# A change to a kernel

A Trainium2 kernel in Tile for eight cores. Each change is traced through the code before it is run; then its result is given, and at the end why.

## The inputs

From the reference program:

~~~python
kernel_name = 'mk_macaron_d1_jaxref_r8_0dc3fc'
~~~

The reference program's inputs, by name, type and shape, before any split over the cores:

~~~text
L0_attn_hidden_states: bfloat16 [16, 256, 128]
L0_attn_Wq: bfloat16 [128, 128]
L0_attn_Wk: bfloat16 [128, 128]
L0_attn_Wv: bfloat16 [128, 128]
L0_attn_Wo: bfloat16 [128, 128]
L0_ffn_gate_w: bfloat16 [8, 128]
L0_ffn_expert_bias: bfloat16 [8]
L0_ffn_w1: bfloat16 [8, 128, 352]
L0_ffn_w2: bfloat16 [8, 352, 128]
L0_ffn_w3: bfloat16 [8, 128, 352]
~~~

## The kernel

This version passes the check below.

~~~python
import numpy as np
import concourse.tile as tile
import concourse.bass as bass
from concourse import mybir
from concourse.masks import make_identity
BF = mybir.dt.bfloat16
F32 = mybir.dt.float32
I32 = mybir.dt.int32
ACTF = mybir.ActivationFunctionType
ALU = mybir.AluOpType
AX = mybir.AxisListType
ET = mybir.EngineType
NE, D, HID = 8, 128, 352
KC = (128, 128, 96)
EPS = 1e-5
LNEXP = "natural_log_exp_and_others"
def input_shard_spec():
    return {"L0_attn_hidden_states": (("core_a", "core_b", "hbm"), None, None)}
def constants():
    t = np.zeros((128, 30), np.float32)
    for p in range(128):
        t[p, (p % 32) // 8] = 1.0
        t[p, 4:12] = np.arange(8) - 100
        t[p, 12:20] = 8.0 ** np.arange(8)
        t[p, 20] = p if p < 8 else 0
        for e in range(8):
            t[p, 21 + e] = 1.0 if p < e else (-100.0 if p == e else 0.0)
        t[p, 29] = 1.0
    return t
def drive(main, side, every=1):
    for _ in main:
        for _ in range(every):
            next(side, None)
    for _ in side:
        pass
def kernel(tc, ins, outs):
    nc = tc.nc
    x_d = ins["L0_attn_hidden_states"]
    out = outs[0]
    V, S, G, T = nc.vector, nc.scalar, nc.gpsimd, nc.tensor
    tab_d = nc.inline_tensor(constants(), name="ctab")
    with tc.sbuf_pool(name="const", bufs=1) as cp, tc.sbuf_pool(name="work", bufs=1) as wp, \
            tc.psum_pool(name="ps", bufs=1, reuse_waits="tile") as pp_, \
            tc.manual_schedule(engines={ET.PE, ET.DVE, ET.Activation}):
        nbufs = {"S": 3, "a": 2, "m": 1, "o": 1, "y": 1}
        turn = [0]
        def bank(shape, dt, tags):
            turn[0] += 1
            tag = tags[turn[0] % len(tags)]
            return pp_.tile(shape, dt, name="ps_" + tag, tag=tag, bufs=nbufs[tag])
        S.preload_act_table_set(LNEXP)
        xb = cp.tile([128, 4, D], BF, name="xb")
        nc.sync.dma_start(out=xb[:].rearrange("p (b c) d -> p b c d", b=2),
                          in_=x_d.rearrange("b (p c) d -> p b c d", c=2))
        gate = cp.tile([8, D], BF, name="gate")
        nc.scalar.dma_start(out=gate[:], in_=ins["L0_ffn_gate_w"][:, :])
        tab = cp.tile([128, 30], F32, name="tab")
        nc.scalar.dma_start(out=tab[:], in_=tab_d[:, :])
        bias = cp.tile([128, NE], BF, name="bias")
        nc.scalar.dma_start(out=bias[:], in_=ins["L0_ffn_expert_bias"].rearrange("(o e) -> o e", o=1).to_broadcast([128, NE]))
        w1 = cp.tile([128, NE, HID], BF, name="w1")
        w3 = cp.tile([128, NE, HID], BF, name="w3")
        w2 = cp.tile([128, NE, 3, D], BF, name="w2")
        for lo, hi_ in ((0, 4), (4, 8)):
            for t, nm in ((w1, "L0_ffn_w1"), (w3, "L0_ffn_w3")):
                nc.sync.dma_start(out=t[:, lo:hi_, :], in_=ins[nm][lo:hi_, :, :].rearrange("e d h -> d e h"))
            nc.sync.dma_start(out=w2[:, lo:hi_, 0:2, :],
                              in_=ins["L0_ffn_w2"][lo:hi_, 0:256, :].rearrange("e (p k) d -> p e k d", k=2))
            nc.sync.dma_start(out=w2[0:96, lo:hi_, 2, :],
                              in_=ins["L0_ffn_w2"][lo:hi_, 256:352, :].rearrange("e p d -> p e d"))
        wqkvo = cp.tile([128, 4, D], BF, name="wqkvo")
        for i, nm in enumerate(("Wq", "Wk", "Wv", "Wo")):
            nc.sync.dma_start(out=wqkvo[:, i, :], in_=ins["L0_attn_" + nm][:, :])
        ident = cp.tile([128, 128], BF, name="ident")
        make_identity(nc, ident[:])
        epst = cp.tile([128, 1], F32, name="epst")
        G.memset(epst[:], EPS)
        cb = cp.tile([128, 30], BF, name="cb")
        G.tensor_copy(cb[:], tab[:])
        hmask = tab[:, 0:4]
        iota = tab[:, 4:12]
        pow8 = tab[:, 12:20]
        ecol = cb[:, 20:21]
        tri = cb[:, 21:29]
        ones = cb[:, 29:30]
        Pm, us, w8, sT = [], [], [], []
        for b in range(2):
            for lst, n, nm in ((Pm, 8, "Pm"), (us, 1, "us"), (w8, 1, "w8"), (sT, 256, "sT")):
                t = cp.tile([128, n], BF, name="%s%d" % (nm, b))
                G.memset(t[:], 0.0)
                lst.append(t)
        vaug = [cp.tile([128, 2, 16, 9], BF, name="vaug%d" % b) for b in range(2)]
        for b in range(2):
            G.memset(vaug[b][:, :, :, 8:9], 1.0)
        gT = cp.tile([128, 2, NE], BF, name="gT")
        wT = cp.tile([128, 4, D], BF, name="wT")
        hiT = [wp.tile([128, 256], BF, name="hiT%d" % b) for b in range(2)]
        hbs = [[wp.tile([128, 256], BF, name="hb%d%d" % (b, k)) for k in range(3)] for b in range(2)]
        xss = [[wp.tile([128, 256], BF, name="xs%d%d" % (b, i)) for i in range(2)] for b in range(2)]
        x1 = [wp.tile([128, 2, D], F32, name="x1_%d" % b) for b in range(2)]
        x2 = [wp.tile([128, 2, D], F32, name="x2_%d" % b) for b in range(2)]
        kT = [wp.tile([128, 256], BF, name="kT%d" % b) for b in range(2)]
        qm = [wp.tile([128, 4, 256], BF, name="qm%d" % b) for b in range(2)]
        mine = [wp.tile([128, 2, D], BF, name="mine%d" % b) for b in range(2)]
        ofin = [None, None]
        def copy(eng):
            return S.copy if eng is S else eng.tensor_copy
        def rsqrt(var, n, tag):
            v = wp.tile([128, n], F32, name="nv", tag=tag + "nv")
            y = wp.tile([128, n], F32, name="ny", tag=tag + "ny")
            t = wp.tile([128, n], F32, name="nt", tag=tag + "nt")
            G.tensor_scalar(v[:], var, EPS, None, op0=ALU.add)
            G.tensor_scalar(y[:].bitcast(I32), v[:].bitcast(I32), -0.5, 1597463007.0, op0=ALU.mult, op1=ALU.add)
            for _ in range(3):
                G.tensor_tensor(t[:], y[:], y[:], op=ALU.mult)
                G.tensor_tensor(t[:], t[:], v[:], op=ALU.mult)
                G.tensor_scalar(t[:], t[:], -0.5, 1.5, op0=ALU.mult, op1=ALU.add)
                G.tensor_tensor(y[:], y[:], t[:], op=ALU.mult)
            return y
        def rsqrt_act(var, n, tag):
            r = wp.tile([128, n], F32, name="rstd", tag=tag + "rs")
            S.activation(r[:], var, ACTF.Ln, bias=epst[:])
            S.activation(r[:], r[:], ACTF.Exp, scale=-0.5)
            return r
        def ln_stats(x, n, tag):
            st = wp.tile([128, n, 6], F32, name="st", tag=tag + "st")
            mv = wp.tile([128, n, 2], F32, name="mv", tag=tag + "mv")
            for c in range(n):
                V.bn_stats(st[:, c, :], x[:, c, :])
            for c in range(n):
                V.bn_aggr(mv[:, c, :], st[:, c, :])
            return mv
        def gate_prep(tags):
            gs = cp.tile([8, 1], F32, name="gs")
            V.tensor_reduce(gs[:], gate[:], axis=AX.X, op=ALU.add)
            V.tensor_scalar(gs[:], gs[:], 1.0 / D, None, op0=ALU.mult)
            gh = cp.tile([8, 2, D], BF, name="gh")
            V.tensor_scalar(gh[:, 0, :], gate[:], gs[:], None, op0=ALU.subtract)
            V.scalar_tensor_tensor(gh[:, 1, :], gate[:], gs[:], gh[:, 0, :], op0=ALU.subtract, op1=ALU.subtract)
            pg = bank([128, 2, NE], BF, tags)
            for i in range(2):
                T.transpose(pg[:, i, :], gh[:, i, :], ident[0:8, 0:8])
            V.tensor_copy(gT[:], pg[:])
        def router(x, bs, exact, key, tags, ev, res, lazy):
            n = 2 * len(bs)
            c_ = range(n)
            def bc(t):
                return t.unsqueeze(2).to_broadcast([128, n, NE])
            def transposes(srcs, dst):
                pt = bank([128, len(srcs) * 128], BF, tags)
                for i, s in enumerate(srcs):
                    T.transpose(pt[:, i * 128:(i + 1) * 128], s, ident[:])
                copy(ev)(dst, pt[:])
            xT = wp.tile([128, 512], BF, name="xT", tag=key + "xT")
            if exact:
                transposes([x[:, c, :] for c in c_], xT[:])
                mv = ln_stats(x, n, key)
                gate_prep(tags)
            else:
                yield
                xh = wp.tile([128, n, D], BF, name="xh", tag=key + "xh")
                xl = wp.tile([128, n, D], BF, name="xl", tag=key + "xl")
                V.tensor_copy(xh[:], x[:])
                V.tensor_tensor(xl[:], x[:], xh[:], op=ALU.subtract)
                yield
                mv = ln_stats(x, n, key)
                yield
            rstd = rsqrt(mv[:, :, 1], n, key) if lazy else rsqrt_act(mv[:, :, 1], n, key)
            if not exact:
                transposes([xh[:, c, :] for c in c_] + [xl[:, c, :] for c in c_], xT[:])
            yield
            lg = bank([128, n, NE], F32, tags)
            terms = [(0, 0), (0, 1)] + ([] if exact else [(n, 0)])
            for c in c_:
                for i, (off, j) in enumerate(terms):
                    T.matmul(lg[:, c, :], lhsT=xT[:, (c + off) * 128:(c + off + 1) * 128], rhs=gT[:, j, :],
                             start=i == 0, stop=i == len(terms) - 1)
            m = wp.tile([128, n], F32, name="m", tag=key + "m")
            V.tensor_reduce(m[:], lg[:], axis=AX.X, op=ALU.max)
            ez = wp.tile([128, n, NE], F32, name="ez", tag=key + "ez")
            z = wp.tile([128, n, NE], F32, name="z", tag=key + "z")
            V.tensor_tensor(z[:], lg[:], bc(m[:]), op=ALU.subtract)
            V.tensor_tensor(z[:], z[:], bc(rstd[:]), op=ALU.mult)
            hi = wp.tile([128, n, D], BF, name="hi", tag=key + "hi")
            for c in c_:
                V.tensor_scalar(hi[:, c, :], x[:, c, :], mv[:, c, 0:1], None, op0=ALU.subtract)
            yield
            S.activation(ez[:], z[:], ACTF.Exp)
            if key != "r0":
                S.preload_act_table(ACTF.Silu)
            for j, b in enumerate(bs):
                transposes([hi[:, 2 * j + c, :] for c in range(2)], hiT[b][:])
            sm = wp.tile([128, n], F32, name="sm", tag=key + "sm")
            V.tensor_reduce(sm[:], ez[:], axis=AX.X, op=ALU.add)
            sel = wp.tile([128, n, NE], F32, name="sel", tag=key + "sel")
            for c in c_:
                V.scalar_tensor_tensor(sel[:, c, :], bias[:], sm[:, c:c + 1], ez[:, c, :], op0=ALU.mult, op1=ALU.add)
            top = wp.tile([128, n, 8], F32, name="top", tag=key + "top")
            for c in c_:
                V.max(top[:, c, :], sel[:, c, :])
            mk = wp.tile([128, n, NE], BF, name="mk", tag=key + "mk")
            V.tensor_tensor(mk[:], sel[:], top[:, :, 1:2].to_broadcast([128, n, NE]), op=ALU.is_ge)
            rr = wp.tile([128, n], F32, name="rr", tag=key + "rr")
            V.reciprocal(rr[:], sm[:])
            V.tensor_tensor(rr[:], rr[:], rstd[:], op=ALU.mult)
            yield
            pc = bank([8, 2], F32, tags)
            for j in range(len(bs)):
                for c in range(2):
                    T.matmul(pc[:, j:j + 1], lhsT=mk[:, 2 * j + c, :], rhs=ones, start=c == 0, stop=c == 1)
            for j, b in enumerate(bs):
                V.tensor_scalar(us[b][0:8, :], pc[:, j:j + 1], 0.5, None, op0=ALU.is_gt)
            wgt = wp.tile([128, n, NE], BF, name="wgt", tag=key + "wgt")
            for c in c_:
                V.scalar_tensor_tensor(wgt[:, c, :], ez[:, c, :], rr[:, c:c + 1], mk[:, c, :], op0=ALU.mult, op1=ALU.mult)
            yield
            px = bank([8, 2], F32, tags)
            for j, b in enumerate(bs):
                T.matmul(px[:, j:j + 1], lhsT=tri, rhs=us[b][:], start=True, stop=True)
            ps = bank([8, n * 128], BF, tags)
            for c in c_:
                T.transpose(ps[:, c * 128:(c + 1) * 128], wgt[:, c, :], ident[:])
            junk = wp.tile([8, 8], F32, name="junk", tag=key + "junk")
            for j, b in enumerate(bs):
                with nc.allow_low_precision(reason="powers of eight"):
                    V.scalar_tensor_tensor(junk[:], iota[0:8, :], px[:, j:j + 1], pow8[0:8, :],
                                           op0=ALU.is_equal, op1=ALU.mult, accum_out=w8[b][0:8, :])
                V.tensor_scalar(Pm[b][0:8, :], iota[0:8, :], px[:, j:j + 1], None, op0=ALU.is_equal)
            for j, b in enumerate(bs):
                copy(ev)(sT[b][0:8, :], ps[:, j * 256:(j + 1) * 256])
            yield
            pl = bank([1, 4], F32, tags)
            for j, b in enumerate(bs):
                T.matmul(pl[:, 2 * j:2 * j + 1], lhsT=w8[b][:], rhs=ecol, start=True, stop=True)
                T.matmul(pl[:, 2 * j + 1:2 * j + 2], lhsT=us[b][:], rhs=ones, start=True, stop=True)
            li = wp.tile([1, 4], I32, name="li", tag=key + "li")
            V.tensor_copy(li[:, 0:n], pl[:, 0:n])
            for j, b in enumerate(bs):
                res[b] = li[0:1, 2 * j:2 * j + 2]
        why = "expert numbers and their count, made on chip from one-hot rows"
        def scaled(b, i, tags):
            sb = bank([128, 256], F32, tags)
            T.matmul(sb[:], lhsT=Pm[b][:, i:i + 1].to_broadcast([128, 128]), rhs=sT[b][:], start=True, stop=True)
            V.tensor_tensor(xss[b][i % 2][:], hiT[b][:], sb[:], op=ALU.mult)
        def ffn(b, li, tags, yout, nested=False):
            hb = hbs[b]
            scaled(b, 0, tags)
            W = nc.values_load(li[:, 0:1], engines=[ET.PE, ET.DVE, ET.Activation], min_val=0, max_val=8 ** 8 - 1,
                               skip_runtime_bounds_check_because=why)
            ids = [(W >> (3 * i)) & 7 for i in range(8)]
            y = bank([128, 2, D], F32, ["y"])
            yout.append(y)
            def mm2(e, k, first):
                M = KC[k]
                for c in range(2):
                    T.matmul(y[:, c, :], lhsT=hb[k][0:M, c * 128:(c + 1) * 128],
                             rhs=w2[0:M, bass.ds(e, 1), k, :].rearrange("p o d -> p (o d)"),
                             start=first and k == 0 and c == 0, stop=True, skip_group_check=True)
            def block(i):
                for k in range(3):
                    M = KC[k]
                    ab = bank([128, 2, 256], F32, tags)
                    for j, w in enumerate((w1, w3)):
                        wk = w[:, bass.ds(ids[i], 1), k:256:2] if k < 2 else w[:, bass.ds(ids[i], 1), 256:352]
                        T.matmul(ab[0:M, j, :], lhsT=wk.rearrange("p o d -> p (o d)"), rhs=xss[b][i % 2][:], start=True, stop=True)
                    if k == 0 and i < 7:
                        scaled(b, i + 1, tags)
                    if i > 0:
                        mm2(ids[i - 1], k, i == 1)
                    sl = wp.tile([128, 256], BF, name="sl", tag="sl", bufs=3)
                    S.activation(sl[0:M, :], ab[0:M, 0, :], ACTF.Silu)
                    V.tensor_tensor(hb[k][0:M, :], sl[0:M, :], ab[0:M, 1, :], op=ALU.mult)
                    yield
            def rest(i):
                with tc.If(W > 8 ** i - 1):
                    for _ in block(i):
                        pass
                    if i < 7:
                        rest(i + 1)
            yield
            def deep(i):
                with tc.If(W > 8 ** i - 1) as c:
                    for _ in block(i):
                        pass
                    if i < 7:
                        deep(i + 1)
                    else:
                        for k in range(3):
                            mm2(ids[7], k, False)
                with c.Else():
                    for k in range(3):
                        mm2(ids[i - 1], k, False)
            yield from block(0)
            if nested:
                yield from block(1)
                deep(2)
                return
            nu = nc.values_load(li[:, 1:2], engines=[ET.PE], min_val=0, max_val=8, skip_runtime_bounds_check_because=why)
            last = ((W << 3) >> (nu * 3)) & 7
            yield from block(1)
            for i in (2, 3):
                with tc.If(W > 8 ** i - 1):
                    for _ in block(i):
                        pass
                yield
            rest(4)
            yield
            for k in range(3):
                mm2(last, k, False)
        def prep(b, y, tags, ev, lazy):
            V.scalar_tensor_tensor(x1[b][:], y[:], 0.5, xb[:, 2 * b:2 * b + 2, :], op0=ALU.mult, op1=ALU.add)
            mv = ln_stats(x1[b], 2, "at%d" % b)
            if lazy:
                rstd = rsqrt(mv[:, :, 1], 2, "at%d" % b)
            yield
            if not lazy:
                rstd = rsqrt_act(mv[:, :, 1], 2, "at%d" % b)
                yield
            xn = wp.tile([128, 2, D], BF, name="xn", tag="xn", bufs=2)
            for c in range(2):
                V.tensor_scalar(xn[:, c, :], x1[b][:, c, :], mv[:, c, 0:1], rstd[:, c:c + 1], op0=ALU.subtract, op1=ALU.mult)
            yield
            pt = bank([128, 256], BF, tags)
            for c in range(2):
                T.transpose(pt[:, c * 128:(c + 1) * 128], xn[:, c, :], ident[:])
            xnT = wp.tile([128, 256], BF, name="xnT", tag="xnT", bufs=2)
            copy(ev)(xnT[:], pt[:])
            yield
            pq = bank([128, 512], F32, tags)
            T.matmul(pq[:, 0:256], lhsT=wT[:, 0, :], rhs=xnT[:], start=True, stop=True)
            T.matmul(pq[:, 256:512], lhsT=wT[:, 1, :], rhs=xnT[:], start=True, stop=True)
            qT = wp.tile([128, 256], BF, name="qT", tag="qT", bufs=2)
            V.tensor_copy(qT[:], pq[:, 0:256])
            copy(ev)(kT[b][:], pq[:, 256:512])
            for j in range(4):
                V.tensor_scalar(qm[b][:, j, :], qT[:], hmask[:, j:j + 1], None, op0=ALU.mult)
            yield
            pv = bank([128, 2, D], F32, tags)
            for c in range(2):
                T.matmul(pv[:, c, :], lhsT=xnT[:, c * 128:(c + 1) * 128], rhs=wT[:, 2, :], start=True, stop=True)
            V.tensor_copy(vaug[b][:, :, :, 0:8], pv[:].rearrange("p c (h d) -> p c h d", d=8))
        def attn(b):
            tiles = [(n, tci, gi) for n in range(4) for tci in range(2) for gi in range(2)]
            sps, pts = {}, {}
            o = None
            def score(t):
                n, tci, gi = tiles[t]
                g = n % 2 * 2 + gi
                r = slice(32 * g, 32 * g + 32)
                sps[t] = bank([128, 2, 256], F32, ["S"])
                T.matmul(sps[t][:], lhsT=kT[b][r, tci * 128: tci * 128 + 128],
                         rhs=qm[b][r, n // 2 * 2:n // 2 * 2 + 2, :], start=True, stop=True)
            def pv(n, q):
                gi, jj = q // 2, q % 2
                h = 4 * (n % 2 * 2 + gi) + 2 * (n // 2) + jj
                for sc in range(2):
                    for tci in range(2):
                        T.matmul(o[:, sc, h, :], lhsT=pts[n, tci, gi][:, jj, sc * 128:(sc + 1) * 128],
                                 rhs=vaug[b][:, tci, h, :], start=n == 0 and q == 0 and sc == 0 and tci == 0,
                                 stop=tci == 1, skip_group_check=True)
            for t in range(3):
                score(t)
            yield
            for t in range(16):
                n = t // 4
                pe = wp.tile([128, 2, 256], BF, name="pe", tag="pe", bufs=12)
                S.activation(pe[:], sps[t][:], ACTF.Exp, scale=float(1 / np.sqrt(8)))
                pts[tiles[t]] = pe
                if t + 3 < 16:
                    score(t + 3)
                if n > 0:
                    if o is None:
                        o = ofin[b] = bank([128, 2, 16, 9], F32, ["o"])
                    pv(n - 1, t % 4)
                yield
            for q in range(4):
                pv(3, q)
        def tail(b, tags, ev):
            o = ofin[b]
            rl = wp.tile([128, 2, 16, 1], F32, name="rl", tag="rl", bufs=2)
            V.reciprocal(rl[:], o[:, :, :, 8:9])
            ao = wp.tile([128, 2, 16, 8], BF, name="ao", tag="ao", bufs=2)
            V.tensor_tensor(ao[:].rearrange("p a h d -> p (a h) d"), o[:].rearrange("p a h d -> p (a h) d")[:, :, 0:8],
                            rl[:].rearrange("p a h d -> p (a h) d").to_broadcast([128, 32, 8]), op=ALU.mult)
            yield
            pt = bank([128, 256], BF, tags)
            for sc in range(2):
                T.transpose(pt[:, sc * 128:(sc + 1) * 128], ao[:, sc, :, :].rearrange("p h d -> p (h d)"), ident[:])
            aoT = wp.tile([128, 256], BF, name="aoT", tag="aoT", bufs=2)
            copy(ev)(aoT[:], pt[:])
            yield
            py = bank([128, 2, D], F32, tags)
            for sc in range(2):
                T.matmul(py[:, sc, :], lhsT=aoT[:, sc * 128:(sc + 1) * 128], rhs=wT[:, 3, :], start=True, stop=True)
            V.tensor_tensor(x2[b][:], py[:], x1[b][:], op=ALU.add)
        def chain(*gens):
            for g in gens:
                yield from g
        def step(g, n=1):
            for _ in range(n):
                next(g, None)
        wide = ["S", "S", "S", "a", "a"]
        busy = ["m", "a", "a"]
        r1 = {}
        step(router(xb, [0, 1], True, "r1", ["m", "o", "S"], S, r1, False), 99)
        ys, ys2 = [], []
        f0 = ffn(0, r1[0], wide, ys, True)
        step(f0, 4)
        pw = bank([128, 512], BF, ["o"])
        for i in range(4):
            T.transpose(pw[:, i * 128:(i + 1) * 128], wqkvo[:, i, :], ident[:])
        S.copy(wT[:], pw[:])
        step(f0, 3)
        f1 = ffn(1, r1[1], wide, ys2)
        step(f1)
        step(f0)
        p0 = prep(0, ys[0], ["m", "o"], S, True)
        step(f1, 2)
        step(p0)
        step(f1, 5)
        step(p0)
        step(f1)
        step(p0)
        step(f1)
        step(p0, 9)
        a0 = attn(0)
        step(f1)
        S.preload_act_table_set(LNEXP)
        step(a0)
        step(f1)
        p1 = prep(1, ys2[0], busy, V, False)
        r2 = {}
        step(p1)
        step(a0, 2)
        for _ in range(6):
            step(p1)
            step(a0, 2)
        step(p1, 9)
        a1 = attn(1)
        step(a0, 2)
        step(a1)
        step(a0, 2)
        step(a1)
        side = chain(tail(0, busy, V), router(x2[0], [0], False, "r0", busy, V, r2, False))
        for i in range(13):
            step(side)
            step(a1)
        step(side, 99)
        ys, ys2 = [], []
        f0 = ffn(0, r2[0], wide, ys)
        step(f0)
        step(a1, 99)
        S.preload_act_table(ACTF.Silu)
        side = chain(tail(1, ["m", "o"], V), router(x2[1], [1], False, "r2", ["m", "o"], V, r2, True))
        for _ in range(7):
            step(side)
            step(f0)
        step(f0, 3)
        S.preload_act_table_set(LNEXP)
        V.scalar_tensor_tensor(mine[0][:], ys[0][:], 0.5, x2[0][:], op0=ALU.mult, op1=ALU.add)
        step(side, 99)
        f1 = ffn(1, r2[1], wide, ys2, True)
        step(f1, 99)
        V.scalar_tensor_tensor(mine[1][:], ys2[0][:], 0.5, x2[1][:], op0=ALU.mult, op1=ALU.add)
        ov = out.rearrange("(r b) (p c) d -> b r p c d", b=2, c=2)
        for b in range(2):
            every = wp.tile([128, 8, 256], BF, name="every%d" % b)
            with tc.collective(replica_groups=[list(range(8))], shared_outs=[every[:]], sems=1) as cc:
                (recv,) = cc.sems
                cc.remote_dma_broadcast_einops(every[:], mine[b][:].rearrange("p c d -> p (c d)"), remote_sem=recv, repeat="R p f -> S p R f")
                cc.wait_inc(recv, 16, acquire=[every[:]])
            ev_ = every[:].rearrange("p r (c d) -> p r c d", c=2)
            for r in range(8):
                nc.sync.dma_start(out=ov[b, r], in_=ev_[:, r])
~~~

## The check

Each version is built for the chip and then run in the instruction-level simulator with its race detector on. The run must end, and the outputs must be finite and agree with the reference within bounds. A version can fail by a data race, a semaphore race, a deadlock, NaN or inf, wrong values, a read of memory that it has not written, or a refusal by the build. The simulator fills memory that was never written with NaN and refuses most reads of bytes that still belong to an earlier tile. Tile gives a tile its slot at its first write; tiles of one tag take their slots in the order in which the code first writes them, while other ready work may be reordered; a deadlock over slots is found when the kernel is built.

## Change 1, to the kernel above

~~~diff
--- before.py
+++ after.py
@@ -275,11 +275,11 @@
                 with tc.If(W > 8 ** i - 1):
                     for _ in block(i):
                         pass
-                    if i < 7:
+                    if i % 2 == 0:
                         rest(i + 1)
             yield
             def deep(i):
-                with tc.If(W > 8 ** i - 1) as c:
+                with tc.If(W > 8 ** i - 1, preferred_fallthrough_block=False) as c:
                     for _ in block(i):
                         pass
                     if i < 7:
@@ -304,6 +304,8 @@
                         pass
                 yield
             rest(4)
+            yield
+            rest(6)
             yield
             for k in range(3):
                 mm2(last, k, False)
@@ -404,29 +406,33 @@
         r1 = {}
         step(router(xb, [0, 1], True, "r1", ["m", "o", "S"], S, r1, False), 99)
         ys, ys2 = [], []
-        f0 = ffn(0, r1[0], wide, ys, True)
+        f0 = ffn(0, r1[0], wide, ys)
         step(f0, 4)
         pw = bank([128, 512], BF, ["o"])
         for i in range(4):
             T.transpose(pw[:, i * 128:(i + 1) * 128], wqkvo[:, i, :], ident[:])
         S.copy(wT[:], pw[:])
         step(f0, 3)
-        f1 = ffn(1, r1[1], wide, ys2)
+        step(f0, 1)
+        late = list(wide)
+        f1 = ffn(1, r1[1], late, ys2)
         step(f1)
-        step(f0)
+        step(f0, 1)
+        step(f1, 3)
+        step(f0, 3)
         p0 = prep(0, ys[0], ["m", "o"], S, True)
-        step(f1, 2)
         step(p0)
-        step(f1, 5)
+        step(f1, 3)
         step(p0)
         step(f1)
         step(p0)
         step(f1)
         step(p0, 9)
         a0 = attn(0)
-        step(f1)
+        late[:] = ["a"]
+        step(a0)
+        step(f1, 2)
         S.preload_act_table_set(LNEXP)
-        step(a0)
         step(f1)
         p1 = prep(1, ys2[0], busy, V, False)
         r2 = {}
@@ -455,8 +461,11 @@
         for _ in range(7):
             step(side)
             step(f0)
-        step(f0, 3)
+        step(f0, 2)
+        step(side)
+        step(f0, 2)
         S.preload_act_table_set(LNEXP)
+        step(f0)
         V.scalar_tensor_tensor(mine[0][:], ys[0][:], 0.5, x2[0][:], op0=ALU.mult, op1=ALU.add)
         step(side, 99)
         f1 = ffn(1, r2[1], wide, ys2, True)
~~~

### Trace

1. The hunks, in order.
 - `rest`: the recursion guard `i < 7` becomes `i % 2 == 0`.
 - `deep`: its `tc.If` gains `preferred_fallthrough_block=False`.
 - End of `ffn`: a yield and `rest(6)` after `rest(4)`. Touches `hb`, `xss`, `y`, and tags S and a.
 - First half: `f0` is no longer nested. `f1` takes the list `late`; the steps of `f0`, `f1`, `p0`, `a0` are reordered; `late[:] = ["a"]`. Touches tags y, S, a, m and o.
 - Second half: one `step(side)` between `f0` steps, and the last `f0` work counted anew around `S.preload_act_table_set(LNEXP)`.

2. Which experts does the new `rest` run? `rest(4)` runs block 4; 4 is even, so `rest(5)` nests and runs block 5; 5 is odd and stops. `rest(6)` runs 6 and nests 7; 7 stops. With six experts chosen, W lies in [8^5, 8^6): blocks 4 and 5 run and `W > 8 ** 6 - 1` is false. With eight, all run. Block 5 executes `scaled(b, 6, tags)` into `xss[b][0]`, which block 6 reads, and block 6's `mm2(ids[5], k, ...)` reads `hb` left by block 5. Each expert is taken once.

3. Yields of the unnested `ffn`: 1 after the setup; 2 to 4 block 0; 5 to 7 block 1; 8 `If` 2; 9 `If` 3; 10 `rest(4)`; 11 `rest(6)`. The 12th step issues the three `mm2(last, k, False)` and ends.
 First-half `f0`: 4+3+1+1+3 = 12, complete. First-half `f1`: 1+3+3+1+1+2+1 = 12, complete before `p1` takes its first step. Second-half `f0`: 1+7+2+2 = 12, complete before `mine[0]` is formed; the extra `step(f0)` falls on a finished generator, and `next(g, None)` absorbs it. No expert product is left out of either y.

4. Does unnested `f0` have its count? It loads `li[:, 1:2]` from `res[0] = li[0:1, 0:2]`. For r1, n = 4, so `V.tensor_copy(li[:, 0:n], pl[:, 0:n])` writes columns 0 to 3, and column 1 is the matmul of `us[0]` with `ones`. It is written before the load. `last` shifts W by 3 up and by 3·nu down: for nu = 8 the digit is number 7, and W<<3 stays below 2^27. Correct digit. The live values on PE grow by `nu` and `last` of `f0` beside W of `f1`; that is a few registers, and no limit is printed that this reaches.

5. Tag y has one slot. Does `f1` write y before `f0`'s y is read? With PE in program order, that would be a cycle.
 `f1` gets its tile at step 1, with no write. Steps 2 to 4 are block 0, where `if i > 0` skips `mm2`. Then `step(f0, 3)` issues `rest(4)`, `rest(6)` and the final products, and `step(p0)` reads y in `V.scalar_tensor_tensor(x1[b][:], y[:], ...)`. Only the following `step(f1, 3)` enters block 1 and writes y. The order is f0 writes, read, f1 writes, so the slot passes on without a cycle. `f1`'s first `mm2` has `start` true at k = 0, c = 0, which clears the bank's bits as the Trainium skill's PSUM page describes; c = 1 then overwrites where bits are clear.

6. Interleaving f0 and f1: `hbs[b]` and `xss[b]` are per batch. Each `ab` is read by Silu and the DVE multiply in the same trip, each `sb` by its multiply at once, so no S or a slot stays held across a yield of `ffn`. `sl` has three slots and is consumed at once. Nothing is shared but rotating slots.

7. After `p0` ends, `step(a0)` issues three scores and holds all three S slots; their Exps come at later `a0` steps, behind `f1` on ACT. Would `f1` then wait for S? `late[:] = ["a"]` alters the same list object that `f1` received as `tags`, and `block` reads `tags` at each `bank` call, so blocks 4 to 7 use only tag a.
 Two slots by hand, block 4: k = 0 `ab` takes slot 0, `sb` slot 1; DVE reads `sb`, then, after Silu, `ab`. The `ab` of k = 1 and that of k = 2 take the slots that these reads free. PE needs nothing that is queued behind it. Block 5 starts alike. No cycle here; had `late` kept S, there would have been one.

8. Do the scores have inputs? They read `kT[0]` and `qm[0]`, written in `p0`'s fourth step; `step(p0, 9)` precedes. `p0`'s `pt`, `pq` and `pv` on m or o are each read within their step, so a repeated tag merely waits. The attention `o` tile comes at t = 4, after those reads. `p0` itself needs `wT`, written by `S.copy` from `pw` earlier. All written first.

9. ACT tables, first half: the two `f1` steps with Silu precede `S.preload_act_table_set(LNEXP)`; the step after it is only `mm2`. The first Exp of `a0` and `rsqrt_act` of `p1` follow. Order agrees.

10. ACT tables, second half. `side` yields: tail 1, 2; router 3, 4, 5, 6 (transposes), 7 (after `hi`). The loop takes 7. The new `step(side)` is the eighth: it issues `S.activation(ez[:], z[:], ACTF.Exp)` while Silu was the last preload, then `S.preload_act_table(ACTF.Silu)`. `rest(6)` follows with Silu, then the LNEXP preload, and the last `f1` starts its Silu under LNEXP, since the router's Silu preload has already passed. Is this a wrong function?
 The Trainium skill, on ScalarE tables, says a missing function gives a wrong result without a fault, but also that a back-end pass puts a load before every activation that needs one, and places loads per block. So the explicit calls advance loads; missing ones cost switches. The printed lines do not show that the pass is disabled. This remains the one doubt about values; the expected effect is lost time.

11. Data of that eighth step: `z` and `rstd` come from steps 6 and 7; `hiT[1]` is rewritten after the first-half `f1` finished reading it; banks m and o are copied out by V at once. `f0` uses `hiT[0]` and `xss[0]`. No overlap, no held slot.

12. `mine[0]` reads y after all 12 `f0` steps; the last `f1` writes y from its block 1, later on PE, after that read is issued on DVE. Slot y is free in time.

13. `preferred_fallthrough_block=False` names a branch layout by its wording; the `Else` partner stays. `deep` is now used only by the last `f1`, whose `rest` is not called. Whether the builder has this keyword is not printed; nothing shown refuses it.

14. Weighing: slots, counts and expert order close. The riskiest new access is the scores' hold on all S slots during `f1`'s conditional blocks; `late[:] = ["a"]` closes it. Next stands y, closed by `step(p0)` before `step(f1, 3)`. The displaced preload and the unseen keyword are residual doubts. The forecast is a pass.

Verdict before the run: it passes the check (chance of passing: 83 in 100).

### Result

The version passed the check.

## Why change 1 passed

A near version deadlocked:

~~~text
concourse.bass_interp.DeadlockException: Deadlock detected!
Tile ps_S_711 (needed by I-699, BassTileConditionalBlock from kernel.py::275) is waiting for a slot of tag 'S' of pool 'ps' (bufs=3); all of that tag's slots are held by ps_S_693, ps_S_695, ps_S_697.
If the tiles on a line above must be live at the same time, raise bufs= for their tag or give some of them another tag.
Core 0, ins I-755, BassTileConditionalBlock from kernel.py::275 deadlocked waiting for instruction I-746, InstTensorTensor from kernel.py::272 to complete in instruction I-755
[cut]
~~~

From that version to this one:

~~~diff
--- before.py
+++ after.py
@@ -415,5 +415,6 @@
         step(f0, 3)
         step(f0, 1)
-        f1 = ffn(1, r1[1], wide, ys2)
+        late = list(wide)
+        f1 = ffn(1, r1[1], late, ys2)
         step(f1)
         step(f0, 1)
@@ -429,4 +430,5 @@
         step(p0, 9)
         a0 = attn(0)
+        late[:] = ["a"]
         step(a0)
         step(f1, 2)
~~~

The riskiest place is the moved `step(a0)`. It issues three `score` calls, each taking a slot of tag S (`nbufs` gives S 3). Their Exps come in later `a0` steps, behind the two `f1` steps that run `rest(4)` and `rest(6)`. The engines `ET.PE, ET.DVE, ET.Activation` are under `tc.manual_schedule`, so a block needing S would wait for Exps placed after it.

`late[:] = ["a"]` prevents this. `ffn` got the list object `late`, and `block` passes `tags` to `bank` on each call. After nine `f1` steps, blocks 4 to 7 therefore draw only on tag a, whose two slots are read within the same block. `list(wide)` leaves `wide` intact for the later calls.

The near version passed `wide`. Its message says ps_S_711, needed by the conditional block I-699, waits for tag S with ps_S_693, ps_S_695 and ps_S_697 holding all slots; these are likely the three scores. The rule, a tag's slot must be freed before its next tile is written, comes from the check and the message. In the starting kernel, the last `f1` step that does any work (the eleventh, the final products) stood before `step(a0)`; the `step(f1)` printed after it falls on a finished generator.

On a chip. No chip run of this version is shown, and a pass in the simulator leaves that open.

The trace in hindsight. The forecast was right, and step 7 decided it: S held by three scores, `late` moving blocks 4 to 7 to tag a. The near run confirms its sentence that keeping S would give a cycle.

Step 6 is false in "Nothing is shared but rotating slots": both `ffn` generators also read `w1`, `w3` and `w2`. Those are only read, so its conclusion holds.

The recounts stand: 12 steps for each of `f0` and `f1` in the first half, 12 for the second-half `f0`, `kT[0]` in `p0`'s fourth step, Exp in the eighth `side` step.

The pass settles the doubts on `preferred_fallthrough_block`, register growth in step 4 and, for the simulator only, the displaced Silu preload of step 10. Steps 4, 10 and 13 rested on unprinted builder behaviour.

To carry over. When a change moves work that holds all slots of a PSUM tag ahead of conditional blocks on manually ordered engines, check that every later block draws from other tags until the holder's reader has been issued.
